# A change to a kernel

A Trainium2 kernel in raw Bass. Each change is traced through the code before it is run; then its result is given, and at the end why.

## The inputs

From the reference program:

~~~python
kernel_name = 'mk_gnn_resnorm_d1_gnn_r64_535133'
_drawn_inputs = setup_inputs
def setup_inputs(seed: int=0):
    np.random.seed(seed)
    _w = jnp.asarray
    def _rec_inputs():
        import jax
        import jax.numpy as jnp
        _gk = jax.random.key(seed)
        x = -0.0002117 + 1 * jax.random.normal(jax.random.fold_in(_gk, 1), (100000, 256), jnp.float32)
        src = jax.random.randint(jax.random.fold_in(_gk, 2), (25000,), 0, 100000, jnp.int32)
        dst = jax.random.randint(jax.random.fold_in(_gk, 3), (25000,), 0, 100000, jnp.int32)
        _o = jnp.argsort(dst, stable=True)
        src = src[_o]
        dst = dst[_o]
        return (x, src, dst)
    x, src, dst = _rec_inputs()
    def _L0_gnn_setup():
        import jax, jax.numpy as jnp
        import numpy as np
        N_NODES = 100000
        N_EDGES = 25000
        D_FEAT = 256
        HIDDEN = 256
        OUT = 256
        def _glorot(key, shape):
            fan_in, fan_out = shape
            lim = np.sqrt(6.0 / (fan_in + fan_out))
            return jax.random.uniform(key, shape, jnp.float32, -lim, lim)
        def _sage_conv(x, src, dst, W_l, b_l, W_r):
            msgs = x[src]
            agg = jax.ops.segment_sum(msgs, dst, num_segments=N_NODES)
            deg = jax.ops.segment_sum(jnp.ones((src.shape[0],), x.dtype), dst, num_segments=N_NODES)
            mean = agg / jnp.maximum(deg, 1.0)[:, None]
            return mean @ W_l + b_l + x @ W_r
        key = jax.random.key(seed)
        ks = jax.random.split(key, 8)
        x = jax.random.normal(ks[0], (N_NODES, D_FEAT), jnp.float32)
        edge_index = jax.random.randint(ks[1], (2, N_EDGES), 0, N_NODES, jnp.int64)
        return {'x': x, 'edge_index': edge_index, 'W1_l': _glorot(ks[2], (D_FEAT, HIDDEN)), 'b1': jnp.zeros((HIDDEN,), jnp.float32), 'W1_r': _glorot(ks[3], (D_FEAT, HIDDEN)), 'W2_l': _glorot(ks[4], (HIDDEN, HIDDEN)), 'b2': jnp.zeros((HIDDEN,), jnp.float32), 'W2_r': _glorot(ks[5], (HIDDEN, HIDDEN)), 'W3': _glorot(ks[6], (HIDDEN, OUT)), 'b3': jnp.zeros((OUT,), jnp.float32)}
    _L0_gnn_all = _L0_gnn_setup()
    _L0_gnn_in = {k: v for k, v in _L0_gnn_all.items() if k in ('W1_l', 'b1', 'W1_r', 'W2_l', 'b2', 'W2_r', 'W3', 'b3')}
    del _L0_gnn_all
    return {'x': x, 'src': src, 'dst': dst, 'L0_gnn_W1_l': _L0_gnn_in['W1_l'], 'L0_gnn_b1': _L0_gnn_in['b1'], 'L0_gnn_W1_r': _L0_gnn_in['W1_r'], 'L0_gnn_W2_l': _L0_gnn_in['W2_l'], 'L0_gnn_b2': _L0_gnn_in['b2'], 'L0_gnn_W2_r': _L0_gnn_in['W2_r'], 'L0_gnn_W3': _L0_gnn_in['W3'], 'L0_gnn_b3': _L0_gnn_in['b3']}
def setup_inputs(seed=0):
    import zlib
    import numpy as np
    out = dict(_drawn_inputs(seed))
    spreads = {'L0_gnn_b1': (0.0, 0.1), 'L0_gnn_b2': (0.0, 0.1), 'L0_gnn_b3': (0.0, 0.1)}
    factors = {}
    for name, (base, spread) in spreads.items():
        noise = np.random.default_rng([zlib.crc32(name.encode()), seed]).standard_normal(out[name].shape)
        drawn = base * np.exp(spread * noise) if base else spread * noise
        out[name] = jnp.asarray(drawn.astype(out[name].dtype))
    for name, factor in factors.items():
        out[name] = (out[name] * factor).astype(out[name].dtype)
    return out
~~~

## The kernel

This version passes the check below. Parts that the changes do not touch are left out, as marked.

~~~python
from contextlib import ExitStack
import concourse.bass as bass
from concourse import mybir
P = 128
S = 4
G = S * P
U = 4
EPS = 1e-5
FAR = 1 << 20
def build(nc, x, src, dst, W1_l, b1, W1_r, W2_l, b2, W2_r, W3, b3, out):
    f32, f32r, i32 = mybir.dt.float32, mybir.dt.float32r, mybir.dt.int32
    ALU, ACT = mybir.AluOpType, mybir.ActivationFunctionType
    N, D = x.shape
    E = src.shape[0]
    K = D // P
    NG = -(-N // G)
    NI = NG // U
    NE = -(-E // G)
    EP = NE * G
    NT = EP // P
    Q = EP // 256
# ... lines 22 to 26 left out
    X1R, X2R, X3, X1L, X2L = range(5)
    with ExitStack() as ctx:
        def sb(name, shape, dt=f32):
            return ctx.enter_context(nc.sbuf_tensor(name, shape, dt))
        def pb(name):
            return ctx.enter_context(nc.psum_tensor(name, [P, K, G], f32))
        def sem(name):
            return ctx.enter_context(nc.semaphore(name))
# ... lines 35 to 38 left out
        ident = sb("ident", [P, P])
# ... lines 40 to 42 left out
        bias = sb("bias", [P, 2, K])
        b1_row = sb("b1_row", [P, D])
        b3_row = sb("b3_row", [P, D])
        eps = sb("eps", [P, 1])
        xn = sb("xn", [P, U, S, D])
        xb = sb("xb", [P, 2, S, D])
# ... lines 49 to 56 stand in the diff
        mv = sb("mv", [P, 2, S, 2])
        sd = sb("sd", [P, 2, S])
# ... lines 59 to 65 stand in the diff
        run = sb("run", [P, K, G])
        mean = sb("mean", [P, K, G])
        mean_hi = sb("mean_hi", [P, K, G], f32r)
        mean_lo = sb("mean_lo", [P, K, G], f32r)
        src_h = sb("src_h", [P, S, D])
        dst_h = sb("dst_h", [P, S, D])
        xdb = sb("xdb", [P, S, D])
        idx = sb("idx", [P, 3, NT], i32)
        own = sb("own", [P, NT], i32)
        base = sb("base", [P, NT], i32)
        slots = sb("slots", [P, NT], i32)
        h_row = sb("h_row", [P, NT], i32)
# ... lines 78 to 85 stand in the diff
        e_f = y[:, :, :, :].rearrange("p a s d -> p (a s) d")[:, 0:4]
        p_src, p_dst, p_prev, p_next = (e_f[0:Q, n] for n in range(4))
        e_w = y[:, :, :, :].rearrange("p a s d -> p (a s) d")
        same, seg_last, count, whole = (e_w[0:Q, n] for n in range(4, 8))
        e_idx = o[:, :, :, :].rearrange("p a s d -> p (a s) d")[:, 0:3]
        tr = o[:, :, :, :].rearrange("p a s d -> p (a s d)")[:, 768:1152].rearrange("p (n c) -> p n c", n=3)
        ones = o[:, :, :, :].rearrange("p a s d -> p (a s d)")[:, 1152:1408]
        rdeg = o[:, :, :, :].rearrange("p a s d -> p (a s d)")[:, 1408:1664]
        rows3 = o[:, :, :, :].rearrange("p a s d -> p (a s d)")[:, 1664:2048].rearrange("p (n c) -> p n c", n=3)
        w_in, b_in, made, cleared, e_in = (sem(n) for n in ("w_in", "b_in", "made", "cleared", "e_in"))
        w_hi_ok, w_ok, prep, turned_pre, idx_ok = (sem(n) for n in ("w_hi_ok", "w_ok", "prep", "turned_pre", "idx_ok"))
        seg_out, fill_out = sem("seg_out"), sem("fill_out")
        x_in = [sem(f"x_in{u}") for u in range(U)]
        y_out = [sem(f"y_out{b}") for b in range(2)]
        xt_ps, xhi_ok, xlo_ok = sem("xt_ps"), sem("xhi_ok"), sem("xlo_ok")
        l_ps = [sem("l1_ps"), sem("l2_ps")]
        l3_ps = sem("l3_ps")
        hf_ok = [sem("h1f_ok"), sem("h2f_ok")]
        hhi_ok = [sem("h1hi_ok"), sem("h2hi_ok")]
        hlo_ok = [sem("h1lo_ok"), sem("h2lo_ok")]
        xb_ok, y_ok, stats_ok, mv_ok, sd_ok, rs_ok, nb_ok, o_ok = (sem(n) for n in (
# ... lines 107 to 113 stand in the diff
        src_out, dst_out, xdb_out = sem("src_out"), sem("dst_out"), sem("xdb_out")
        stage_ok, tab_out, slot_in, slots_ok = (sem(n) for n in ("stage_ok", "tab_out", "slot_in", "slots_ok"))
        row_ok = sem("row_ok")
        c_hs_in = [sem(f"c_hs_in{b}") for b in range(2)]
        c_hd_in = [sem(f"c_hd_in{b}") for b in range(2)]
        c_xb_in = [sem(f"c_xb_in{b}") for b in range(2)]
        c_seg_in = [sem(f"c_seg_in{b}") for b in range(2)]
        c_out = [sem(f"c_out{b}") for b in range(2)]
        c_hs_ps, c_hd_ps, c_l2_ps, c_l3_ps = (sem(n) for n in (
            "c_hs_ps", "c_hd_ps", "c_l2_ps", "c_l3_ps"))
        c_hs_ok, c_hdhi_ok, c_hdlo_ok, c_run_ok, c_mean_ok, c_mhi_ok, c_mlo_ok = (sem(n) for n in (
            "c_hs_ok", "c_hdhi_ok", "c_hdlo_ok", "c_run_ok", "c_mean_ok", "c_mhi_ok", "c_mlo_ok"))
        c_hf_ok, c_hhi_ok, c_hlo_ok, c_y_ok, c_stats_ok, c_mv_ok, c_sd_ok, c_rs_ok, c_nb_ok, c_o_ok = (sem(n) for n in (
            "c_hf_ok", "c_hhi_ok", "c_hlo_ok", "c_y_ok", "c_stats_ok", "c_mv_ok", "c_sd_ok", "c_rs_ok", "c_nb_ok", "c_o_ok"))
        def after(eng, s, value):
            if not (isinstance(value, int) and value <= 0):
                eng.wait_ge(s, value)
        def rows(t, g):
            first = min(g * G, N - G) if isinstance(g, int) else g * G
            return t[bass.ds(first, G), :].rearrange("(p s) d -> p s d", s=S)
# ... lines 134 to 136 left out
        def passes(eng, body):
            body(0, True, False)
            with eng.Fori(1, NI - 1) as i:
                body(i, False, False)
            body(NI - 1, False, True)
# ... lines 142 to 155 left out
        def _(sp):
# ... lines 157 to 171 left out
            sp.wait_ge(prep, PREP_RDEG)
            for h in range(2):
                sp.dma_start(seg_tab[:, 0, h * 256:(h + 1) * 256], same[h:Q:2, :]).then_inc(seg_out, 16)
                sp.dma_start(seg_tab[:, 1, h * 256:(h + 1) * 256], rdeg[h:Q:2, :]).then_inc(seg_out, 16)
            sp.wait_ge(seg_out, 64)
            def store(g, b):
                sp.wait_ge(o_ok, g + 1)
                sp.dma_start(rows(out, g), o[:, b]).then_inc(y_out[b], 16)
            def edge_store(i, u):
                if u == 0:
# ... lines 182 to 212 stand in the diff
            sp.wait_ge(mean_ok, NI)
            sp.wait_ge(xb_ok, NG)
            sp.wait_ge(xt_ps, NG * K)
            def load(j, b):
                after(sp, c_hd_ps, (j - 1) * K)
                sp.dma_start(xn[:, 2 + b], slots_of(h_tab, j)).then_inc(c_hd_in[b], 16)
                after(sp, c_mean_ok, j - 1)
# ... lines 220 to 235 stand in the diff
                    load(j + 2, b)
                if left:
# ... lines 238 to 240 left out
        def _(pool):
            staged = pool.alloc_register("staged")
            pool.reg_mov(staged, 1)
            def wait_staged():
                pool.wait_ge(stage_ok, pool.snap(staged, min_val=1, max_val=10 * NE))
# ... lines 246 to 287 left out
            def look_up(m):
# ... lines 289 to 293 left out
                nc.gpsimd.tensor_copy(t_stage[:, 0], idx[:, 0, bass.ds(m * S, S)]).then_inc(stage_ok, 1)
# ... lines 295 to 299 left out
            def batch(i, half, phase):
                if phase == 0 or (phase == 1 and half == 0):
# ... lines 302 to 324 stand in the diff
                        pool.wait_ge(xd_in, 16 * S * (i + 1))
                        after(pool, xdb_out, 16 * i)
                        nc.gpsimd.tensor_tensor(xdb[:, :, :], xe[:, 1],
                                                b3_row[:, :].unsqueeze(1).to_broadcast([P, S, D]), ALU.add).then_inc(xdb_ok, 1)
                        batch(i, 0, phase)
                    if u == 1 and not last:
                        gather(i + 1, 0, xs_ps, xs_in)
                    if u == 2 and not last:
                        gather(i + 1, 1, xd_ps, xd_in)
                    if u == (1 if last else 3):
                        batch(i, 1, phase)
# ... lines 336 to 339 left out
            body(0, True, False, 0)
            with pool.Fori(1, MIDDLE) as i:
                body(i, False, False, 0)
            body(MIDDLE, False, False, 1)
# ... lines 344 to 353 stand in the diff
            pool.wait_ge(xt_ps, NG * K)
            def fetch(j, b):
                after(pool, c_hs_in[b], 0 if isinstance(j, int) and j < 2 else slot_use(j - 2, b, 16 * S))
                after(pool, c_hs_ps, (j - 1) * K)
# ... lines 358 to 363 left out
            def scatter(j, b):
                after(pool, c_out[b], 0 if isinstance(j, int) and j < 2 else slot_use(j - 2, b, 16 * S))
                nc.gpsimd.tensor_copy(c_stage[:, b, 1], idx[:, 2, bass.ds(j * S, S)]).then_inc(stage_ok, 1)
                wait_staged()
                pool.wait_ge(c_o_ok, pool.snap(scattered, min_val=1, max_val=NE))
# ... lines 369 to 371 left out
                        out=out, out_offset=bass.IndirectOffsetOnAxis(ap=c_stage[:, b, 1, s:s + 1], axis=0),
                        in_=o[:, b, s], in_offset=None, bounds_check=N - 1, oob_is_err=False).then_inc(c_out[b], 16)
# ... lines 374 to 382 stand in the diff
                if left > 1:
                    fetch(j + 2, b)
# ... lines 385 to 396 left out
        def _(act):
# ... lines 398 to 400 left out
            act.dma_start(e_int[QF:Q, 0, 0:QR], src[FULL:E].rearrange("(a j) -> a j", a=1)).then_inc(e_in, 16)
            act.dma_start(e_int[0:QF, 1], dst[0:FULL].rearrange("(q j) -> q j", j=256)).then_inc(e_in, 16)
            act.dma_start(e_int[QF:Q, 1, 0:QR], dst[FULL:E].rearrange("(a j) -> a j", a=1)).then_inc(e_in, 16)
            act.dma_start(e_int[0:1, 2, 1:256], dst[0:255].rearrange("(a j) -> a j", a=1)).then_inc(e_in, 16)
            act.dma_start(e_int[1:QF, 2], dst[255:FULL - 1].rearrange("(q j) -> q j", j=256)).then_inc(e_in, 16)
            act.dma_start(e_int[QF:Q, 2, 0:QR + 1], dst[FULL - 1:E].rearrange("(a j) -> a j", a=1)).then_inc(e_in, 16)
            act.dma_start(e_int[0:QF, 3], dst[1:FULL + 1].rearrange("(q j) -> q j", j=256)).then_inc(e_in, 16)
# ... lines 408 to 482 stand in the diff
                act.wait_ge(c_mv_ok, j + 1)
                nc.scalar.activation(sd[:, b], mv[:, b, :, 1], ACT.Sqrt, bias=eps[:, :]).then_inc(c_sd_ok, 1)
            def finish_edges(j, b):
                after(act, c_out[b], 0 if isinstance(j, int) and j < 2 else slot_use(j - 2, b, 16 * S))
                act.wait_ge(c_nb_ok, j + 1)
                for s in range(S):
# ... lines 489 to 495 stand in the diff
                if left:
# ... lines 497 to 500 left out
                if left:
# ... lines 502 to 508 stand in the diff
                    finish_edges(j - 2, b)
# ... lines 510 to 515 left out
        def _(dve):
            done = [0]
            def link(ins):
                done[0] += 1
                ins.then_inc(prep, 1)
                dve.wait_ge(prep, done[0])
# ... lines 522 to 532 left out
            link(nc.vector.tensor_tensor_scan(count, same, ones[0:Q, :], 0.0, ALU.mult, ALU.add))
            link(nc.vector.tensor_tensor_scan(whole, same, ones[0:Q, :], 1.0, ALU.mult, ALU.mult))
            link(nc.vector.tensor_copy(tr[0:Q, 0, 0:1], count[:, 255:256]))
            link(nc.vector.tensor_copy(tr[0:Q, 1, 0:1], whole[:, 255:256]))
            assert done[0] == PREP_ENDS
            dve.wait_ge(turned_pre, 1)
# ... lines 539 to 578 stand in the diff
            def averages(g, b, stats_s, mv_s):
# ... lines 580 to 582 left out
            def aggregate(b, mv_s):
                for s in range(S):
                    ins = nc.vector.bn_aggr(mv[:, b, s], stats[:, s])
                ins.then_inc(mv_s, 1)
            def factors(g, b, sd_s, rs_s, nb_s):
                dve.wait_ge(sd_s, g + 1)
# ... lines 589 to 662 stand in the diff
            nc.vector.memset(run[:, :, G - 1:G], 0.0).then_inc(c_run_ok, K)
            def scan(j, b, k):
                if k == 0:
                    dve.wait_ge(c_seg_in[b], slot_use(j, b))
                dve.wait_ge(c_hs_ok, j * K + k + 1)
                dve.wait_ge(c_run_ok, j * K + k + 1)
                nc.vector.tensor_tensor_scan(run[:, k], seg_of(b)[:, 0:G], h_full[:, 0, k], run[:, k, G - 1:G], ALU.mult, ALU.add)\
                    .then_inc(c_run_ok, 1)
            def means(j, b):
                dve.wait_ge(c_run_ok, (j + 2) * K)
                after(dve, c_mhi_ok, j)
                nc.vector.tensor_tensor(mean[:, :, :], run[:, :, :], seg_of(b)[:, G:2 * G].unsqueeze(1).to_broadcast([P, K, G]), ALU.mult)\
# ... lines 675 to 681 stand in the diff
                nc.vector.tensor_tensor(xt_lo[:, b], mean[:, :, :], xt_hi[:, b].bitcast(f32), ALU.subtract).then_inc(c_mlo_ok, 1)
            def low_second(j, b, k):
                dve.wait_ge(c_hhi_ok, j * K + k + 1)
                nc.vector.tensor_tensor(h_lo[:, b, k], h_full[:, 1, k], h_hi[:, b, k].bitcast(f32), ALU.subtract).then_inc(c_hlo_ok, 1)
# ... lines 686 to 692 stand in the diff
            def factors_edges(j, b):
# ... lines 694 to 731 left out
        def _(pe):
            def turn(ps, rows_of, k):
                for s in range(S):
                    ins = nc.tensor.transpose(ps[:, k, s * P:(s + 1) * P], rows_of[:, s, k * P:(k + 1) * P], ident[:, :])
                return ins
            def columns(parts, ps, m):
                first = True
                for w, hi, lo in parts:
                    for k in range(K):
                        for wx, a in ((w_hi, hi), (w_lo, hi), (w_hi, lo)):
                            end = k == K - 1 and a is lo and w == parts[-1][0]
                            ins = nc.tensor.matmul(ps[:, m], wx[:, w, k, m * P:(m + 1) * P], a[:, k], start=first, stop=end)
                            first = False
                return ins
            def by_rows(parts, ps, s):
                first = True
                for w, hi, lo in parts:
                    for k in range(K):
                        for a, wx in ((hi, w_hi), (hi, w_lo), (lo, w_hi)):
                            end = k == K - 1 and a is lo and w == parts[-1][0]
                            ins = nc.tensor.matmul(ps[:, s // 2, s % 2 * D:(s % 2 + 1) * D], a[:, k, s * P:(s + 1) * P],
# ... lines 753 to 862 stand in the diff
                    last_layer(j, b, c_hlo_ok, c_y_ok, c_l3_ps)
# ... lines 864 to 867 left out
PREP_RDEG = 18
# ... lines 869 to 889 left out
~~~

## The check

Each version is built for the chip and then run in the instruction-level simulator with its race detector on. The run must end, and the outputs must be finite and agree with the reference within bounds. A version can fail by a data race, a semaphore race, a deadlock, NaN or inf, wrong values, a read of memory that it has not written, or a refusal by the build. The simulator fills memory that was never written with NaN and refuses most reads of bytes that still belong to an earlier tile.

## Change 1, to the kernel above

~~~diff
--- before.py
+++ after.py
@@ -49,8 +49,8 @@
         xt_hi = sb("xt_hi", [P, 2, K, G], f32r)
         xt_lo = sb("xt_lo", [P, 2, K, G], f32r)
         h_full = sb("h_full", [P, 2, K, G])
-        h_hi = sb("h_hi", [P, 2, K, G], f32r)
-        h_lo = sb("h_lo", [P, 2, K, G], f32r)
+        h_hi = sb("h_hi", [P, 3, K, G], f32r)
+        h_lo = sb("h_lo", [P, 3, K, G], f32r)
         y = sb("y", [P, 2, S, D])
         o = sb("o", [P, 2, S, D])
         stats = sb("stats", [P, S, 6])
@@ -59,7 +59,6 @@
         rs = sb("rs", [P, 2, S])
         nb = sb("nb", [P, 2, S])
         xe = sb("xe", [P, 2, S, D])
-        xe_full = sb("xe_full", [P, 2, K, G])
         xe_hi = sb("xe_hi", [P, 2, K, G], f32r)
         xe_lo = sb("xe_lo", [P, 2, K, G], f32r)
         seg = sb("seg", [P, 2, G])
@@ -78,8 +77,7 @@
         e_stage = sb("e_stage", [P, 2, S], i32)
         t_stage = sb("t_stage", [P, 3, S], i32)
         c_stage = sb("c_stage", [P, 2, 2, S], i32)
-        ps_x, ps_h1, ps_h2, ps_y = pb("ps_x"), pb("ps_h1"), pb("ps_h2"), pb("ps_y")
-        ps_h = [ps_h1, ps_h2]
+        pair = [pb(f"pair{n}") for n in range(4)]
         pre = h_full[:, :, :, :].rearrange("p a k g -> p (a k g)")
         e_int = pre[0:Q, 0:1024].bitcast(i32).rearrange("p (a j) -> p a j", a=4)
         fill = pre[:, 1024:1824].bitcast(i32)
@@ -107,7 +105,6 @@
             "xb_ok", "y_ok", "stats_ok", "mv_ok", "sd_ok", "rs_ok", "nb_ok", "o_ok"))
         xs_in, xd_in, seg_in = sem("xs_in"), sem("xd_in"), sem("seg_in")
         xs_ps, xd_ps, src_ps, dst_ps = sem("xs_ps"), sem("xd_ps"), sem("src_ps"), sem("dst_ps")
-        xsf_ok, xdf_ok = sem("xsf_ok"), sem("xdf_ok")
         xshi_ok, xdhi_ok, mhi_ok = sem("xshi_ok"), sem("xdhi_ok"), sem("mhi_ok")
         run_ok, mean_ok, xs_ok, xd_ok, mlo_ok = (sem(n) for n in ("run_ok", "mean_ok", "xs_ok", "xd_ok", "mlo_ok"))
         src_ok, dst_ok, xdb_ok = sem("src_ok"), sem("dst_ok"), sem("xdb_ok")
@@ -182,31 +179,38 @@
                     sp.wait_ge(xdb_ok, i + 1)
                     sp.dma_start(slots_of(xdb_tab, i), xdb[:, :, :]).then_inc(xdb_out, 16)
                 if u == 2:
-                    sp.wait_ge(src_ok, (i + 1) * K)
+                    sp.wait_ge(src_ok, i + 1)
                     sp.dma_start(slots_of(h_tab, i, EP), src_h[:, :, :]).then_inc(src_out, 16)
                 if u == 3:
-                    sp.wait_ge(dst_ok, (i + 1) * K)
+                    sp.wait_ge(dst_ok, i + 1)
                     sp.dma_start(slots_of(h_tab, i), dst_h[:, :, :]).then_inc(dst_out, 16)
             def body(i, first, last):
                 for u in range(U):
                     g = i * U + u
-                    if not first:
-                        sp.wait_ge(xt_ps, (g - U + 1) * K)
-                        sp.wait_ge(xb_ok, g - U + 1)
-                        sp.dma_start(xn[:, u], rows(x, g)).then_inc(x_in[u], 16)
-                    if not first:
-                        store(g - U, u % 2)
-                        edge_store(i - 1, u)
-                    if u == 1:
+                    if not last:
+                        sp.wait_ge(xt_ps, (g + 1) * K)
+                        sp.wait_ge(xb_ok, g + 1)
+                        sp.dma_start(xn[:, u], rows(x, g + U)).then_inc(x_in[u], 16)
+                    if u == 0:
                         after(sp, mean_ok, i)
                         sp.dma_start(seg[:, :, :].rearrange("p a g -> p (a g)"),
                                      seg_tab[bass.ds(i, 1), :, :].rearrange("j a g -> j (a g)").to_broadcast([P, 2 * G]))\
                             .then_inc(seg_in, 16)
-            passes(sp, body)
-            store(NG - U, 0)
-            edge_store(NE - 1, 0)
-            edge_store(NE - 1, 2)
+                    if u == 1:
+                        edge_store(i, 0)
+                    if u == 3:
+                        edge_store(i, 2)
+                    if u == 0 and not first:
+                        edge_store(i - 1, 3)
+                    if not (first and u < 2):
+                        store(g - 2, u % 2)
+            body(0, True, False)
+            with sp.Fori(1, NI - 2) as i:
+                body(i, False, False)
+            body(NI - 2, False, False)
+            body(NI - 1, False, True)
             edge_store(NE - 1, 3)
+            store(NG - 2, 0)
             sp.wait_ge(dst_out, 16 * NE)
             sp.wait_ge(src_out, 16 * NE)
             sp.wait_ge(xdb_out, 16 * NE)
@@ -220,16 +224,13 @@
                 sp.dma_start(seg_of(b), seg_tab[bass.ds(j, 1), :, :].rearrange("j a g -> j (a g)").to_broadcast([P, 2 * G]))\
                     .then_inc(c_seg_in[b], 16)
             def load_x(j, b):
-                after(sp, c_y_ok, (j - 1) * K)
+                after(sp, c_y_ok, j - 1)
                 sp.dma_start(xb[:, b], slots_of(xdb_tab, j)).then_inc(c_xb_in[b], 16)
             load(0, 0)
             sp.wait_ge(c_hs_in[0], 16 * S)
             load(1, 1)
-            store(NG - 3, 1)
-            sp.wait_ge(y_ok, NG * K)
+            sp.wait_ge(y_ok, NG)
             load_x(0, 0)
-            store(NG - 2, 0)
-            sp.wait_ge(y_out[0], 16 * (NG // 2))
             store(NG - 1, 1)
             def step(j, b, left):
                 if left > 1:
@@ -302,23 +303,14 @@
                     note_slots(i * 2 + half)
                 else:
                     look_up(i * 2 + half - HALF)
-            def normalise(b):
-                for s in range(S):
-                    ins = nc.gpsimd.tensor_scalar(o[:, b, s], y[:, b, s], rs[:, b, s:s + 1], nb[:, b, s:s + 1], ALU.mult, ALU.add)
-                ins.then_inc(o_ok, 1)
             def body(i, first, last, phase):
                 for u in range(U):
                     g = i * U + u
                     b = u % 2
-                    after(pool, nb_ok, g - 1)
-                    if not first:
-                        pool.wait_ge(y_out[b], 8 * (g - 2 - b))
                     pool.wait_ge(x_in[u], 16 * (i + 1))
-                    after(pool, y_ok, (g - 1) * K)
+                    after(pool, y_ok, g - 1)
                     nc.gpsimd.tensor_tensor(xb[:, b], xn[:, u],
                                             b3_row[:, :].unsqueeze(1).to_broadcast([P, S, D]), ALU.add).then_inc(xb_ok, 1)
-                    if not (first and u < 2):
-                        normalise(b)
                     if last and u == 2:
                         keep_slots(NE - 1)
                     if u == 0:
@@ -344,10 +336,6 @@
             with pool.Fori(MIDDLE + 1, NI - 1) as i:
                 body(i, False, False, 2)
             body(NI - 1, False, True, 2)
-            def normalise_last(g, b):
-                pool.wait_ge(nb_ok, g + 1)
-                pool.wait_ge(y_out[b], 16 * (NG // 2 - 1))
-                normalise(b)
             pool.wait_ge(row_ok, 1)
             pool.wait_ge(src_out, 16 * NE)
             pool.wait_ge(dst_out, 16 * NE)
@@ -374,9 +362,7 @@
             scattered = pool.alloc_register("scattered")
             pool.reg_mov(scattered, 1)
             fetch(0, 0)
-            normalise_last(NG - 2, 0)
             fetch(1, 1)
-            normalise_last(NG - 1, 1)
             for b in range(2):
                 pool.wait_ge(y_out[b], 16 * (NG // 2))
             def step(j, b, left):
@@ -408,75 +394,74 @@
             act.dma_start(e_int[QF:Q, 3, 0:QR - 1], dst[FULL + 1:E].rearrange("(a j) -> a j", a=1)).then_inc(e_in, 16)
             act.wait_ge(w_in, 80)
             nc.scalar.copy(w_hi[:, :, :, :], w_raw[:, :, :, :]).then_inc(w_hi_ok, 1)
-            def evac_x(g, b):
-                for k in range(K):
-                    act.wait_ge(xt_ps, g * K + k + 1)
-                    nc.scalar.copy(xt_hi[:, b, k], ps_x[:, k]).then_inc(xhi_ok, 1)
-            def evac_h(g, n):
+            def high_x(g, b, ps):
+                act.wait_ge(xt_ps, (g + 1) * K)
+                nc.scalar.copy(xt_hi[:, b], ps[:, :, :]).then_inc(xhi_ok, 1)
+            def high_h(g, n, h, ps):
                 for k in range(K):
                     act.wait_ge(l_ps[n], g * K + k + 1)
-                    nc.scalar.activation(h_full[:, n, k], ps_h[n][:, k], ACT.Relu, bias=bias[:, n, k:k + 1]).then_inc(hf_ok[n], 1)
-                    act.wait_ge(hf_ok[n], g * K + k + 1)
-                    nc.scalar.copy(h_hi[:, n, k], h_full[:, n, k]).then_inc(hhi_ok[n], 1)
+                    after(act, hlo_ok[n], g)
+                    nc.scalar.activation(h_full[:, n, k], ps[:, k], ACT.Relu, bias=bias[:, n, k:k + 1]).then_inc(hf_ok[n], 1)
+                act.wait_ge(hf_ok[n], (g + 1) * K)
+                nc.scalar.copy(h_hi[:, h], h_full[:, n]).then_inc(hhi_ok[n], 1)
             def deviation(g, b):
                 act.wait_ge(mv_ok, g + 1)
                 nc.scalar.activation(sd[:, b], mv[:, b, :, 1], ACT.Sqrt, bias=eps[:, :]).then_inc(sd_ok, 1)
-            def edges(i, u):
+            def normalise(g, b):
+                act.wait_ge(nb_ok, g + 1)
+                after(act, y_out[b], 8 * (g - b))
+                for s in range(S):
+                    ins = nc.scalar.activation(o[:, b, s], y[:, b, s], ACT.Identity, bias=nb[:, b, s:s + 1], scale=rs[:, b, s:s + 1])
+                ins.then_inc(o_ok, 1)
+            def edges(i, u, ps):
                 if u == 0:
-                    for k in range(K):
-                        act.wait_ge(xs_ps, i * K + k + 1)
-                        after(act, run_ok, i * K)
-                        after(act, xs_ok, i)
-                        nc.scalar.copy(xe_full[:, 0, k], ps_x[:, k]).then_inc(xsf_ok, 1)
+                    act.wait_ge(xs_ps, (i + 1) * K)
+                    nc.scalar.copy(xe_hi[:, 0], ps[:, :, :]).then_inc(xshi_ok, 1)
                 if u == 1:
-                    for k in range(K):
-                        act.wait_ge(xd_ps, i * K + k + 1)
-                        after(act, xd_ok, i)
-                        nc.scalar.copy(xe_full[:, 1, k], ps_x[:, k]).then_inc(xdf_ok, 1)
+                    act.wait_ge(xd_ps, (i + 1) * K)
+                    nc.scalar.copy(xe_hi[:, 1], ps[:, :, :]).then_inc(xdhi_ok, 1)
                 if u == 2:
                     act.wait_ge(mean_ok, i + 1)
                     nc.scalar.copy(mean_hi[:, :, :], mean[:, :, :]).then_inc(mhi_ok, 1)
-            def edge_parts(i, u):
-                if u == 0:
-                    act.wait_ge(xsf_ok, (i + 1) * K)
-                    nc.scalar.copy(xe_hi[:, 0], xe_full[:, 0]).then_inc(xshi_ok, 1)
-                if u == 1:
-                    act.wait_ge(xdf_ok, (i + 1) * K)
-                    nc.scalar.copy(xe_hi[:, 1], xe_full[:, 1]).then_inc(xdhi_ok, 1)
-            evac_x(0, 0)
+            high_x(0, 0, pair[2])
             act.wait_ge(b_in, 96)
             act.wait_ge(cleared, 8)
             act.wait_ge(prep, PREP_IDX)
             act.wait_ge(fill_out, 16)
+            high_h(0, 0, 0, pair[0])
+            high_x(1, 1, pair[3])
             def body(i, first, last):
                 for u in range(U):
                     g = i * U + u
-                    evac_h(g, 0)
-                    edges(i, u)
+                    if not (last and u >= 2):
+                        high_x(g + 2, u % 2, pair[u])
                     if not (first and u < 2):
                         deviation(g - 2, u % 2)
-                    if not (last and u == U - 1):
-                        evac_x(g + 1, (u + 1) % 2)
-                    evac_h(g, 1)
-                    edge_parts(i, u)
+                    if not (last and u == 3):
+                        high_h(g + 1, 0, (u + 1) % 2, pair[(u + 1) % 4])
+                    edges(i, u, pair[(u + 2) % 4])
+                    if not (first and u < 2):
+                        normalise(g - 2, u % 2)
+                    high_h(g, 1, 2, pair[u])
                 if last:
-                    deviation(NG - 2, 0)
-                    deviation(NG - 1, 1)
+                    for n in (NG - 2, NG - 1):
+                        deviation(n, n % 2)
+                        normalise(n, n % 2)
             passes(act, body)
             def front(j, b):
                 for k in range(K):
                     act.wait_ge(c_hs_ps, j * K + k + 1)
-                    nc.scalar.activation(h_full[:, 0, k], ps_x[:, k], ACT.Relu).then_inc(c_hs_ok, 1)
+                    nc.scalar.activation(h_full[:, 0, k], pair[0][:, k], ACT.Relu).then_inc(c_hs_ok, 1)
                 for k in range(K):
                     act.wait_ge(c_hd_ps, j * K + k + 1)
-                    nc.scalar.activation(xe_hi[:, b, k], ps_h1[:, k], ACT.Relu).then_inc(c_hdhi_ok, 1)
+                    nc.scalar.activation(xe_hi[:, b, k], pair[1][:, k], ACT.Relu).then_inc(c_hdhi_ok, 1)
             def mean_high(j, b):
                 act.wait_ge(c_mean_ok, j + 1)
                 nc.scalar.copy(xt_hi[:, b], mean[:, :, :]).then_inc(c_mhi_ok, 1)
             def second(j, b, k):
                 after(act, c_hlo_ok, (j - 1) * K + k + 1)
                 act.wait_ge(c_l2_ps, j * K + k + 1)
-                nc.scalar.activation(h_full[:, 1, k], ps_h2[:, k], ACT.Relu, bias=bias[:, 1, k:k + 1]).then_inc(c_hf_ok, 1)
+                nc.scalar.activation(h_full[:, 1, k], pair[2][:, k], ACT.Relu, bias=bias[:, 1, k:k + 1]).then_inc(c_hf_ok, 1)
                 act.wait_ge(c_hf_ok, j * K + k + 1)
                 nc.scalar.copy(h_hi[:, b, k], h_full[:, 1, k]).then_inc(c_hhi_ok, 1)
             def deviation_edges(j, b):
@@ -489,7 +474,7 @@
                     ins = nc.scalar.activation(o[:, b, s], y[:, b, s], ACT.Identity, bias=nb[:, b, s:s + 1], scale=rs[:, b, s:s + 1])
                 ins.then_inc(c_o_ok, 1)
             act.wait_ge(dst_out, 16 * NE)
-            act.wait_ge(hlo_ok[1], NG * K)
+            act.wait_ge(hlo_ok[1], NG)
             front(0, 0)
             mean_high(0, 0)
             def step(j, b, left):
@@ -502,7 +487,6 @@
                     mean_high(j + 1, 1 - b)
                 second(j, b, 1)
                 if isinstance(j, int) and j == 0:
-                    act.wait_ge(o_ok, NG)
                     for n in range(2):
                         act.wait_ge(y_out[n], 16 * (NG // 2))
                 if not (isinstance(j, int) and j < 2):
@@ -539,40 +523,39 @@
             for n in range(3):
                 for h in range(2):
                     c = (2 * n + h) * P
-                    nc.vector.tensor_copy(idx[:, n, h:NT:2], ps_h2[:, c // G, c % G:c % G + Q]).then_inc(idx_ok, 1)
+                    nc.vector.tensor_copy(idx[:, n, h:NT:2], pair[1][:, c // G, c % G:c % G + Q]).then_inc(idx_ok, 1)
             dve.wait_ge(turned_pre, 2)
-            link(nc.vector.tensor_copy(rows3[0:1, 0:2], ps_y[0:1, 0, 0:256].rearrange("p (n c) -> p n c", n=2)))
+            link(nc.vector.tensor_copy(rows3[0:1, 0:2], pair[3][0:1, 0, 0:256].rearrange("p (n c) -> p n c", n=2)))
             link(nc.vector.tensor_tensor_scan(rows3[0:1, 2, 0:Q], rows3[0:1, 1, 0:Q], rows3[0:1, 0, 0:Q], 0.0, ALU.mult, ALU.add))
             link(nc.vector.tensor_copy(tr[0:1, 2, 1:Q], rows3[0:1, 2, 0:Q - 1]))
             assert done[0] == PREP_CARRY
             dve.wait_ge(w_hi_ok, 1)
             nc.vector.tensor_tensor(w_lo[:, X1R], w_raw[:, X1R], w_hi[:, X1R].bitcast(f32), ALU.subtract).then_inc(w_ok, 1)
-            def low_x(g, b):
-                for k in range(K):
-                    dve.wait_ge(xhi_ok, g * K + k + 1)
-                    nc.vector.tensor_tensor(xt_lo[:, b, k], ps_x[:, k], xt_hi[:, b, k].bitcast(f32), ALU.subtract).then_inc(xlo_ok, 1)
-            low_x(0, 0)
+            def low_x(g, b, ps):
+                dve.wait_ge(xhi_ok, g + 1)
+                nc.vector.tensor_tensor(xt_lo[:, b], ps[:, :, :], xt_hi[:, b].bitcast(f32), ALU.subtract).then_inc(xlo_ok, 1)
+            def low_h(g, n, h):
+                dve.wait_ge(hhi_ok[n], g + 1)
+                nc.vector.tensor_tensor(h_lo[:, h], h_full[:, n], h_hi[:, h].bitcast(f32), ALU.subtract).then_inc(hlo_ok[n], 1)
+            low_x(0, 0, pair[2])
             nc.vector.tensor_tensor(w_lo[:, X1R + 1:], w_raw[:, X1R + 1:], w_hi[:, X1R + 1:].bitcast(f32), ALU.subtract).then_inc(w_ok, 1)
             dve.wait_ge(turned_pre, 3)
-            link(nc.vector.tensor_copy(rows3[:, 1, 0:1], ps_y[:, 0, 0:1]))
+            link(nc.vector.tensor_copy(rows3[:, 1, 0:1], pair[3][:, 0, 0:1]))
             link(nc.vector.scalar_tensor_tensor(count, whole, rows3[0:Q, 1, 0:1], count, ALU.mult, ALU.add))
             link(nc.vector.reciprocal(rdeg[0:Q, :], count))
             assert done[0] == PREP_RDEG
             dve.wait_ge(cleared, 7)
-            def low_h(g, n):
-                for k in range(K):
-                    dve.wait_ge(hhi_ok[n], g * K + k + 1)
-                    nc.vector.tensor_tensor(h_lo[:, n, k], h_full[:, n, k], h_hi[:, n, k].bitcast(f32), ALU.subtract).then_inc(hlo_ok[n], 1)
-            def residual(g, b, l3, y_s):
-                for k in range(K):
-                    dve.wait_ge(l3, g * K + k + 1)
-                    nc.vector.tensor_tensor(y[:, b, 2 * k:2 * k + 2].rearrange("p s d -> p (s d)"), ps_y[:, k],
-                                            xb[:, b, 2 * k:2 * k + 2].rearrange("p s d -> p (s d)"), ALU.add).then_inc(y_s, 1)
+            low_h(0, 0, 0)
+            low_x(1, 1, pair[3])
+            def residual(g, b, l3, y_s, ps):
+                dve.wait_ge(l3, (g + 1) * K)
+                nc.vector.tensor_tensor(y[:, b].rearrange("p s d -> p (s d)"), ps[:, :, :].rearrange("p k g -> p (k g)"),
+                                        xb[:, b].rearrange("p s d -> p (s d)"), ALU.add).then_inc(y_s, 1)
             def moments(g, b, y_s, stats_s, mv_s):
                 sums(g, b, y_s, stats_s)
                 averages(g, b, stats_s, mv_s)
             def sums(g, b, y_s, stats_s):
-                dve.wait_ge(y_s, (g + 1) * K)
+                dve.wait_ge(y_s, g + 1)
                 for s in range(S):
                     ins = nc.vector.bn_stats(stats[:, s], y[:, b, s])
                 ins.then_inc(stats_s, 1)
@@ -589,74 +572,62 @@
                 nc.vector.reciprocal(rs[:, b], sd[:, b]).then_inc(rs_s, 1)
                 dve.wait_ge(rs_s, g + 1)
                 nc.vector.scalar_tensor_tensor(nb[:, b], mv[:, b, :, 0], -1.0, rs[:, b], ALU.mult, ALU.mult).then_inc(nb_s, 1)
-            def residual_rows(g, b):
+            def residual_rows(g, b, ps):
                 dve.wait_ge(xb_ok, g + 1)
                 after(dve, o_ok, g - 1)
-                residual(g, b, l3_ps, y_ok)
+                residual(g, b, l3_ps, y_ok, ps)
             def moments_rows(g, b):
                 moments(g, b, y_ok, stats_ok, mv_ok)
             def factors_rows(g, b):
                 factors(g, b, sd_ok, rs_ok, nb_ok)
-            def edges(i, u):
-                if u == 2:
-                    after(dve, src_out, 16 * i)
-                    for k in range(K):
-                        dve.wait_ge(src_ps, i * K + k + 1)
-                        nc.vector.tensor_tensor(src_h[:, 2 * k:2 * k + 2], ps_x[:, k].rearrange("p (s d) -> p s d", s=2),
-                                                b1_row[:, :].unsqueeze(1).to_broadcast([P, 2, D]), ALU.add).then_inc(src_ok, 1)
-                if u == 3:
-                    after(dve, dst_out, 16 * i)
-                    for k in range(K):
-                        dve.wait_ge(dst_ps, i * K + k + 1)
-                        nc.vector.tensor_tensor(dst_h[:, 2 * k:2 * k + 2], ps_x[:, k].rearrange("p (s d) -> p s d", s=2),
-                                                b1_row[:, :].unsqueeze(1).to_broadcast([P, 2, D]), ALU.add).then_inc(dst_ok, 1)
-            def edge_parts(i, u):
+            def edges(i, u, ps):
                 if u == 0:
+                    dve.wait_ge(xshi_ok, i + 1)
+                    nc.vector.tensor_tensor(xe_lo[:, 0], ps[:, :, :], xe_hi[:, 0].bitcast(f32), ALU.subtract).then_inc(xs_ok, 1)
                     dve.wait_ge(seg_in, 16 * (i + 1))
                     for k in range(K):
-                        dve.wait_ge(xsf_ok, i * K + k + 1)
                         after(dve, run_ok, (i - 1) * K + k + 1)
-                        nc.vector.tensor_tensor_scan(run[:, k], seg[:, 0], xe_full[:, 0, k], run[:, k, G - 1:G], ALU.mult, ALU.add)\
+                        nc.vector.tensor_tensor_scan(run[:, k], seg[:, 0], ps[:, k], run[:, k, G - 1:G], ALU.mult, ALU.add)\
                             .then_inc(run_ok, 1)
                 if u == 1:
-                    dve.wait_ge(xshi_ok, i + 1)
-                    nc.vector.tensor_tensor(xe_lo[:, 0], xe_full[:, 0], xe_hi[:, 0].bitcast(f32), ALU.subtract).then_inc(xs_ok, 1)
+                    dve.wait_ge(xdhi_ok, i + 1)
+                    nc.vector.tensor_tensor(xe_lo[:, 1], ps[:, :, :], xe_hi[:, 1].bitcast(f32), ALU.subtract).then_inc(xd_ok, 1)
                     dve.wait_ge(run_ok, (i + 1) * K)
                     nc.vector.tensor_tensor(mean[:, :, :], run[:, :, :], seg[:, 1:2].to_broadcast([P, K, G]), ALU.mult).then_inc(mean_ok, 1)
                 if u == 2:
-                    dve.wait_ge(xdhi_ok, i + 1)
-                    nc.vector.tensor_tensor(xe_lo[:, 1], xe_full[:, 1], xe_hi[:, 1].bitcast(f32), ALU.subtract).then_inc(xd_ok, 1)
+                    after(dve, src_out, 16 * i)
+                    dve.wait_ge(src_ps, (i + 1) * K)
+                    nc.vector.tensor_tensor(src_h[:, :, :], ps[:, :, :].rearrange("p k (s d) -> p (k s) d", s=2),
+                                            b1_row[:, :].unsqueeze(1).to_broadcast([P, S, D]), ALU.add).then_inc(src_ok, 1)
                     dve.wait_ge(mhi_ok, i + 1)
                     nc.vector.tensor_tensor(mean_lo[:, :, :], mean[:, :, :], mean_hi[:, :, :].bitcast(f32), ALU.subtract).then_inc(mlo_ok, 1)
+                if u == 3:
+                    after(dve, dst_out, 16 * i)
+                    dve.wait_ge(dst_ps, (i + 1) * K)
+                    nc.vector.tensor_tensor(dst_h[:, :, :], ps[:, :, :].rearrange("p k (s d) -> p (k s) d", s=2),
+                                            b1_row[:, :].unsqueeze(1).to_broadcast([P, S, D]), ALU.add).then_inc(dst_ok, 1)
             def body(i, first, last):
                 for u in range(U):
                     g = i * U + u
-                    if u == 2:
-                        edges(i, u)
-                    low_h(g, 0)
+                    if not (last and u >= 2):
+                        low_x(g + 2, u % 2, pair[u])
                     if not (first and u < 2):
                         factors_rows(g - 2, u % 2)
-                    if u == 3:
-                        edges(i, u)
-                    if not (last and u == U - 1):
-                        low_x(g + 1, (u + 1) % 2)
-                    if u == 2:
-                        edge_parts(i, u)
+                    if not (last and u == 3):
+                        low_h(g + 1, 0, (u + 1) % 2)
+                    edges(i, u, pair[(u + 2) % 4])
                     if first and u == 1:
                         dve.wait_ge(seg_out, 64)
                     if not (first and u == 0):
-                        residual_rows(g - 1, (u + 1) % 2)
-                    if u < 2:
-                        edge_parts(i, u)
+                        residual_rows(g - 1, (u + 1) % 2, pair[(u + 3) % 4])
+                        moments_rows(g - 1, (u + 1) % 2)
+                    low_h(g, 1, 2)
                     if last and u == 2:
                         dve.wait_ge(slots_ok, NE)
                         nc.vector.tensor_tensor(h_row[:, :], slots[:, :], base[:, :], ALU.min).then_inc(row_ok, 1)
-                    low_h(g, 1)
-                    if not (first and u == 0):
-                        moments_rows(g - 1, (u + 1) % 2)
                 if last:
                     factors_rows(NG - 2, 0)
-                    residual_rows(NG - 1, 1)
+                    residual_rows(NG - 1, 1, pair[3])
                     moments_rows(NG - 1, 1)
                     factors_rows(NG - 1, 1)
             passes(dve, body)
@@ -675,7 +646,7 @@
                     .then_inc(c_mean_ok, 1)
             def low_dst(j, b, k):
                 dve.wait_ge(c_hdhi_ok, j * K + k + 1)
-                nc.vector.scalar_tensor_tensor(xe_lo[:, b, k], ps_h1[:, k], 0.0, xe_hi[:, b, k].bitcast(f32), ALU.max, ALU.subtract)\
+                nc.vector.scalar_tensor_tensor(xe_lo[:, b, k], pair[1][:, k], 0.0, xe_hi[:, b, k].bitcast(f32), ALU.max, ALU.subtract)\
                     .then_inc(c_hdlo_ok, 1)
             def mean_low(j, b):
                 dve.wait_ge(c_mhi_ok, j + 1)
@@ -686,7 +657,7 @@
             def residual_edges(j, b):
                 dve.wait_ge(c_xb_in[b], slot_use(j, b))
                 after(dve, c_o_ok, j - 1)
-                residual(j, b, c_l3_ps, c_y_ok)
+                residual(j, b, c_l3_ps, c_y_ok, pair[3])
                 sums(j, b, c_y_ok, c_stats_ok)
             def averages_edges(j, b):
                 averages(j, b, c_stats_ok, c_mv_ok)
@@ -753,110 +724,125 @@
                                                    wx[:, w, k], start=first, stop=end)
                             first = False
                 return ins
-            def turn_rows(i, u, g):
+            def turn_rows(i, u, ps):
                 pe.wait_ge(x_in[u], 16 * (i + 1))
                 for k in range(K):
-                    turn(ps_x, xn[:, u], k).then_inc(xt_ps, 1)
+                    turn(ps, xn[:, u], k).then_inc(xt_ps, 1)
+            def first_layer(b, ps):
+                for m in range(K):
+                    columns([(X1R, xt_hi[:, b], xt_lo[:, b])], ps, m).then_inc(l_ps[0], 1)
+            def second_layer(h, ps):
+                for m in range(K):
+                    columns([(X2R, h_hi[:, h], h_lo[:, h])], ps, m).then_inc(l_ps[1], 1)
+            def third_layer(g, ps):
+                pe.wait_ge(hlo_ok[1], g + 1)
+                for s in range(S):
+                    ins = by_rows([(X3, h_hi[:, 2], h_lo[:, 2])], ps, s)
+                    if s % 2:
+                        ins.then_inc(l3_ps, 1)
             pe.wait_ge(cleared, 3)
-            turn_rows(0, 0, 0)
+            turn_rows(0, 0, pair[2])
             pe.wait_ge(cleared, 5)
             pe.wait_ge(prep, PREP_IDX)
             for c in range(6):
-                ins = nc.tensor.transpose(ps_h2[:, c // S, c % S * P:(c % S + 1) * P], e_idx[:, c // 2, c % 2 * P:(c % 2 + 1) * P], ident[:, :])
+                ins = nc.tensor.transpose(pair[1][:, c // S, c % S * P:(c % S + 1) * P], e_idx[:, c // 2, c % 2 * P:(c % 2 + 1) * P], ident[:, :])
             ins.then_inc(turned_pre, 1)
             pe.wait_ge(prep, PREP_ENDS)
             for n in range(2):
-                ins = nc.tensor.transpose(ps_y[:, 0, n * P:(n + 1) * P], tr[:, n], ident[:, :])
+                ins = nc.tensor.transpose(pair[3][:, 0, n * P:(n + 1) * P], tr[:, n], ident[:, :])
             ins.then_inc(turned_pre, 1)
             pe.wait_ge(prep, PREP_CARRY)
-            nc.tensor.transpose(ps_y[:, 0, 0:P], tr[:, 2], ident[:, :]).then_inc(turned_pre, 1)
+            nc.tensor.transpose(pair[3][:, 0, 0:P], tr[:, 2], ident[:, :]).then_inc(turned_pre, 1)
             pe.wait_ge(w_ok, 1)
-            def last_layer(g, b, low_ok, y_s, l3):
-                pe.wait_ge(low_ok, (g + 1) * K)
-                for s in range(S):
-                    if s % 2 == 0:
-                        after(pe, y_s, (g - 1) * K + s // 2 + 1)
-                    ins = by_rows([(X3, h_hi[:, b], h_lo[:, b])], ps_y, s)
-                    if s % 2:
-                        ins.then_inc(l3, 1)
-            def edges(i, u):
+            pe.wait_ge(xlo_ok, 1)
+            first_layer(0, pair[0])
+            pe.wait_ge(prep, PREP_RDEG)
+            turn_rows(0, 1, pair[3])
+            pe.wait_ge(idx_ok, 6)
+            pe.wait_ge(w_ok, 2)
+            def edges(i, u, ps):
                 xs, xd = (xe_hi[:, 0], xe_lo[:, 0]), (xe_hi[:, 1], xe_lo[:, 1])
                 if u == 0:
                     pe.wait_ge(xs_in, 16 * S * (i + 1))
                     for k in range(K):
-                        turn(ps_x, xe[:, 0], k).then_inc(xs_ps, 1)
+                        turn(ps, xe[:, 0], k).then_inc(xs_ps, 1)
                 if u == 1:
                     pe.wait_ge(xd_in, 16 * S * (i + 1))
                     for k in range(K):
-                        turn(ps_x, xe[:, 1], k).then_inc(xd_ps, 1)
+                        turn(ps, xe[:, 1], k).then_inc(xd_ps, 1)
                 if u == 2:
                     pe.wait_ge(xs_ok, i + 1)
                     for s in range(S):
-                        ins = by_rows([(X1R, *xs)], ps_x, s)
+                        ins = by_rows([(X1R, *xs)], ps, s)
                         if s % 2:
                             ins.then_inc(src_ps, 1)
                 if u == 3:
                     pe.wait_ge(mlo_ok, i + 1)
                     pe.wait_ge(xd_ok, i + 1)
                     for s in range(S):
-                        ins = by_rows([(X1R, *xd), (X1L, mean_hi, mean_lo)], ps_x, s)
+                        ins = by_rows([(X1R, *xd), (X1L, mean_hi, mean_lo)], ps, s)
                         if s % 2:
                             ins.then_inc(dst_ps, 1)
-            def ps_x_free(i, u):
+            def edges_left(i, u):
                 if u == 0:
-                    pe.wait_ge(xsf_ok, (i + 1) * K)
+                    after(pe, dst_ok, i)
                 if u == 1:
-                    pe.wait_ge(xdf_ok, (i + 1) * K)
+                    pe.wait_ge(xs_ok, i + 1)
+                    pe.wait_ge(run_ok, (i + 1) * K)
                 if u == 2:
-                    pe.wait_ge(src_ok, (i + 1) * K)
+                    pe.wait_ge(xd_ok, i + 1)
                 if u == 3:
-                    pe.wait_ge(dst_ok, (i + 1) * K)
+                    pe.wait_ge(src_ok, i + 1)
             def body(i, first, last):
                 for u in range(U):
                     g = i * U + u
-                    pe.wait_ge(xlo_ok, (g + 1) * K)
-                    after(pe, hf_ok[0], g * K)
-                    for m in range(K):
-                        columns([(X1R, xt_hi[:, u % 2], xt_lo[:, u % 2])], ps_h1, m).then_inc(l_ps[0], 1)
-                    edges(i, u)
+                    if not (last and u >= 2):
+                        pe.wait_ge(hf_ok[0], (g + 1) * K)
+                        turn_rows(i + (u + 2) // U, (u + 2) % U, pair[u])
+                    if not (last and u == 3):
+                        pe.wait_ge(xlo_ok, g + 2)
+                        edges_left(i, u)
+                        first_layer((u + 1) % 2, pair[(u + 1) % 4])
+                    after(pe, y_ok, g - 1)
+                    edges(i, u, pair[(u + 2) % 4])
                     if not (first and u == 0):
-                        last_layer(g - 1, 1, hlo_ok[1], y_ok, l3_ps)
-                    if not (last and u == U - 1):
-                        ps_x_free(i, u)
-                        turn_rows(i + (u + 1) // U, (u + 1) % U, g + 1)
-                    if first and u == 0:
-                        pe.wait_ge(w_ok, 2)
-                        pe.wait_ge(idx_ok, 6)
-                        pe.wait_ge(prep, PREP_RDEG)
-                    pe.wait_ge(hlo_ok[0], (g + 1) * K)
-                    after(pe, hf_ok[1], g * K)
-                    for m in range(K):
-                        columns([(X2R, h_hi[:, 0], h_lo[:, 0])], ps_h2, m).then_inc(l_ps[1], 1)
+                        third_layer(g - 1, pair[(u + 3) % 4])
+                    pe.wait_ge(hlo_ok[0], g + 1)
+                    if not (last and u >= 2):
+                        pe.wait_ge(xlo_ok, g + 3)
+                    second_layer(u % 2, pair[u])
                 if last:
-                    last_layer(NG - 1, 1, hlo_ok[1], y_ok, l3_ps)
+                    third_layer(NG - 1, pair[3])
             passes(pe, body)
-            pe.wait_ge(dst_ok, NE * K)
-            pe.wait_ge(hf_ok[1], NG * K)
+            def last_layer(g, b, low_ok, y_s, l3):
+                pe.wait_ge(low_ok, (g + 1) * K)
+                after(pe, y_s, g)
+                for s in range(S):
+                    ins = by_rows([(X3, h_hi[:, b], h_lo[:, b])], pair[3], s)
+                    if s % 2:
+                        ins.then_inc(l3, 1)
+            pe.wait_ge(src_ok, NE)
+            pe.wait_ge(dst_ok, NE)
             def turn_edges(j, b):
                 pe.wait_ge(c_hs_in[b], slot_use(j, b, 16 * S))
                 after(pe, c_hs_ok, j * K)
                 for k in range(K):
-                    turn(ps_x, xn[:, b], k).then_inc(c_hs_ps, 1)
+                    turn(pair[0], xn[:, b], k).then_inc(c_hs_ps, 1)
                 pe.wait_ge(c_hd_in[b], slot_use(j, b))
                 after(pe, c_hdlo_ok, j * K)
                 for k in range(K):
-                    turn(ps_h1, xn[:, 2 + b], k).then_inc(c_hd_ps, 1)
+                    turn(pair[1], xn[:, 2 + b], k).then_inc(c_hd_ps, 1)
             turn_edges(0, 0)
             def step(j, b, left):
                 if left:
                     turn_edges(j + 1, 1 - b)
                 if isinstance(j, int) and j == 0:
-                    pe.wait_ge(y_ok, NG * K)
+                    pe.wait_ge(y_ok, NG)
                 pe.wait_ge(c_mlo_ok, j + 1)
                 pe.wait_ge(c_hdlo_ok, (j + 1) * K)
                 after(pe, c_hf_ok, j * K)
                 for m in range(K):
-                    columns([(X2R, xe_hi[:, b], xe_lo[:, b]), (X2L, xt_hi[:, b], xt_lo[:, b])], ps_h2, m).then_inc(c_l2_ps, 1)
+                    columns([(X2R, xe_hi[:, b], xe_lo[:, b]), (X2L, xt_hi[:, b], xt_lo[:, b])], pair[2], m).then_inc(c_l2_ps, 1)
                 if not (isinstance(j, int) and j == 0):
                     last_layer(j - 1, 1 - b, c_hlo_ok, c_y_ok, c_l3_ps)
                 if not left:
~~~

### Trace

1. The diff in order.
- Buffers: `h_hi`, `h_lo` grow from 2 to 3 slots; `xe_full` goes (K=2, G=512).
- PSUM: `ps_x, ps_h1, ps_h2, ps_y` become `pair[0..3]`, each [P,2,512] f32 = 4 KiB, two banks, eight in all.
- Semaphores: `xsf_ok`, `xdf_ok` go. `src_ok`, `dst_ok`, `y_ok`, `xhi_ok`, `xlo_ok`, `hhi_ok`, `hlo_ok` count one per group instead of K.
- SP: loads x four groups ahead, stores g-2, edge stores move.
- Pool: `normalise` leaves; `xb` waits on `y_ok` only.
- ACT: takes `normalise`; `high_x`, `high_h`, `edges` reordered.
- DVE: whole-tile subtracts, scan directly from PSUM, new order.
- PE: pairs rotate; new waits. The edge phase uses `pair[0..3]` and `c_y_ok` semantics change.

2. Space. `h_hi`/`h_lo` add 4 KiB each per partition; `xe_full` frees 8 KiB. The net is zero. PSUM stays at eight banks.

3. Pair rotation for g=4i+u. x of g+2 is turned into pair[u], first layer of g+1 goes into pair[u+1], edges into pair[u+2], third layer of g-1 into pair[u+3], second layer of g into pair[u]. So group g uses: x in pair[(g-2)%4], first layer in pair[g%4], second layer in pair[g%4], third layer at step g+1 in pair[(g+1+3)%4]=pair[g%4]. At step u pair[u] first holds layer 1 of g, then x of g+2, then layer 2 of g.

4. PE waits at step g.
- x(g+2) into pair[u] waits `hf_ok[0] >= (g+1)K`, so ACT has read layer 1 of g.
- First layer g+1 into pair[u+1]: previous occupants are x of step g-3, then layers 2 and 3 of group g-3, and edges at step g-1 (pair[(u-1)+2]=pair[u+1]). `edges_left(i,u)` must cover the edges of step g-1: u=1 waits `xs_ok`, `run_ok`; u=2 `xd_ok`; u=3 `src_ok`; u=0 `dst_ok >= i`. All readers are covered: at u=0 edges ACT copy precedes `xs_ok`, and the scans finish at `run_ok`.
- Edges into pair[u+2] at step g: previous occupant is third layer of g-2 (pair[(g-2)%4]=pair[u+2]), read by residual g-2, so `y_ok >= g-1`. The line `after(pe, y_ok, g - 1)` closes it.
- Third layer g-1 into pair[u+3]: previous is second layer g-1, read by ACT into h_full; `hlo_ok[1] >= g` implies that. Closed.
- Second layer g into pair[u]: x(g+2) read by ACT and DVE, `xlo_ok >= g+3`. Closed. For the last u>=2, pair[u] held layer 1 of g; `hlo_ok[0] >= g+1` follows `hhi_ok`, `hf_ok`. Closed.

5. First trip of the prologue. x(0) in pair[2], layer 1 of 0 in pair[0], x(1) in pair[3]. Step 0: x(2) into pair[0], layer 1 of 1 into pair[1]; edges u=0 into pair[2]. pair[1] held the idx transposes; `idx_ok >= 6` precedes. pair[2] x(0) was released by `xlo_ok >= 1`. pair[3] transposes for prep were read before `PREP_RDEG`, waited before `turn_rows(0,1,pair[3])`. Step 1: edges u=1 go into pair[3] after x(1), and `xlo_ok >= 2` was waited in step 0. Layer 1 of 2 into pair[2] waits `xs_ok >= 1`, `run_ok >= 2`. Is `run_ok` pre-incremented? Its initial memset of `run` is in left-out lines; `after(dve, run_ok, (i-1)*K+k+1)` at i=1 asks k+1, so one increment per scan, no offset. Consistent.

6. SBUF operands. `xt_hi[b]` for g+2 written by ACT after `xt_ps >= (g+3)K`; the PE's reader of `xt_hi[g%2]` is first layer g, earlier in PE order than the transposes of g+2. The transposes follow `hf_ok[0] >= (g+1)K`, which means layer 1 of g completed. `h_hi[:, (g+1)%2]` is written by `high_h(g+1,0)` after layer 1 of g+1, while its earlier reader is second layer g-1, before it on the PE; TensorE matmuls complete in program order per the Trainium skill's TensorE page, so layer 1's semaphore covers it. `h_hi[:,2]` written after layer 2 of g, whose predecessor third layer g-1 is earlier. `h_full[:, n]` reuse waits `hlo_ok[n] >= g`; ACT's own copy precedes `hhi_ok` which precedes `hlo_ok`. For n=0 and g=0 h_full aliases `pre`; ACT waits `cleared`, `PREP_IDX`, `fill_out`, as before.

7. `xe_hi[0]` is rewritten at step 4(i+1) by `edges(i+1,0)` after `xs_ps`; src matmuls at u=2 precede on PE. `xe_lo[0]` likewise. `mean_hi` rewritten after `mean_ok >= i+1`; the PE's readers are the dst matmuls at u=3 of i-1. DVE writes `mean` at u=1 after `xdhi_ok`, after `xd_ps >= (i+1)K`, later on PE. `mean` was read by ACT before `mhi_ok`, which DVE waited. `mean_lo` the same. `xe_lo[1]` is covered too. `seg` reload waits `mean_ok >= i`, later than scans.

8. `xe` gathers: Pool's `gather(i+1,0,xs_ps,xs_in)` still waits on `xs_ps`. Pool's xdb at u==0 or so still reads `xe[:,1]` after `xd_in`, unchanged.

9. `y`, `o`, `stats`. Residual g waits `o_ok >= g-1`, so normalise g-2 has finished with y[b]. `mv[b]`: aggregate g writes; ACT's deviation g-2 read it (`sd_ok >= g-1`), DVE's nb read it earlier, and `factors_rows(g-1)` waits... at step g+1 DVE does factors g-1, then residual g and moments g in mv[g%2]; mv[g%2] was last read by factors g-2 at step g, whose `nb` is waited by ACT and then `o_ok >= g-1`, which DVE waited. Closed. `rs`, `nb` reuse: factors g-2 at step g writes rs[g%2], read by normalise g-4; DVE waited `o_ok >= g-3` at residual g-2. `sd` write by ACT deviation g-2: DVE reciprocal g-4 finished, since ACT waited `nb_ok`. Closed.

10. `y` and `o` alias prep buffers: `e_f`, `same`, `rdeg` in o[:] region 1408..1664 (slot 1's start at 1024), stored by SP into `seg_tab`. First y write waits `seg_out >= 64` by `first and u == 1`. First `o` write follows ACT wait `nb_ok >= 1`, after that. Closed.

11. Store counts. ACT `after(y_out[b], 8*(g-b))`: g=2,b=0 needs 16, store 0 done. Closed. At g=NG-1 needs 8(NG-2)=16(NG/2-1). Fine.

12. Deadlock trial. ACT step g: high_x(g+2) needs PE transposes; deviation g-2 needs `mv_ok >= g-1` from DVE step g-1; high_h(g+1,0) needs layer 1 of g+1; edges; normalise g-2; high_h(g,1). DVE step g: low_x(g+2), factors g-2 (needs ACT deviation g-2, before), low_h(g+1,0), edges, residual g-1 needs `o_ok >= g-2`, that is normalise g-3 in ACT step g-1. PE edges at step g wait `y_ok >= g-1`, residual g-2, DVE step g-1. At u=2 ACT edges wait `mean_ok >= i+1` from DVE u=1. PE edges u=2 wait `xs_ok` from u=0. DVE u=2 waits `src_ps` then `mhi_ok`; ACT gives that after high_h(g+1,0). PE u=3 waits `mlo_ok`. No cycle among engines.

13. SP order. body(i,u): x load g+4 waits `xt_ps >= (g+1)K`, `xb_ok >= g+1`; `seg(i)` at u=0 precedes DVE's scan; it sits behind x load for g=4i, where `xb_ok >= 4i+1` needs Pool `y_ok >= 4i-1`, residual 4i-2, DVE step 4i-1. DVE's seg use is at step 4i. Fine. edge_store(i,0) at u=1 waits `xdb_ok >= i+1`; Pool does it in body u==0. edge_store(i,2) at u=3 waits `src_ok` of step u=2. At last the x load is skipped and the rest runs. store(g-2) waits `o_ok >= g-1`, ACT step g. Store(NG-2), then store(NG-1,1) after `y_ok`. Initial x loads of groups 0..3 were always unrolled outside `if not first`, in left-out lines; the old first trip skipped loads, so they exist there. Pool `x_in[u] >= 16(i+1)` agrees. Loop range 1..NI-2, then NI-2, NI-1: each once. NG = 196, NI = 49.

14. Does x overwrite in the last group matter: `rows(x, g+U)` uses `min` only for an integer g; body(NI-2) is unrolled, so g+U reaches 195 as an integer. That is why NI-2 is peeled. Store: body(NI-1) g-2 up to 193, then 194, 195 integers. Overlap of group 195 on 194's rows in `out` writes 194 and 195 both to DRAM. 195's first row is 99488, 194's rows 99328..99839 overlap. Two DMAs unordered would race. Old code did `sp.wait_ge(y_out[0], 16 * (NG // 2))` between them; the diff removes it.

15. Is that removed wait replaced? After `store(NG - 2, 0)` SP waits `dst_out`, `src_out`, `xdb_out`, `mean_ok`, `xb_ok`, `xt_ps`, runs `load(0,0)`, `c_hs_in[0]`, `load(1,1)`, `y_ok >= NG`, `load_x`, `store(NG-1,1)`. `c_hs_in[0] >= 64` comes from Pool's fetch(0,0). Pool waits `y_out[b] >= 16*(NG//2)` only after `fetch(1, 1)`, so it does not order this. `store(NG-1)` waits `o_ok >= NG` from ACT normalise NG-1, whose wait is `y_out[1] >= 8*(194)`, slot 1 only. Nothing printed waits y_out[0]=1568 before the second store. The Trainium skill's DMA page says two DMAs through the same queue are not ordered in completion. Rows 99488..99839 are written by both. The values agree in mathematics, but the writes are unordered.

16. Remaining edge phase, briefly. `last_layer` there waits `c_y_ok >= g` with one increment each, and `load_x` uses `j-1`; consistent. PE `pair[2]`, `pair[3]` reuse is behind `y_ok >= NG`; `pair[0]`, `pair[1]` behind `src_ok`, `dst_ok`, though pair[0] and pair[1] last held groups 192 and 193, whose `y_ok >= NG-2` was waited at the last step. ACT `hlo_ok[1] >= NG` agrees with the new count.

17. Forecast. The rotation, counts and queue order hold on the printed lines. The one fault is the two final `out` stores over 352 shared rows with the y_out[0] wait removed; the race detector should report unordered DRAM writes.

Verdict before the run: it fails with a data race (chance of passing: 14 in 100).

### Result

The version failed with a data race.

~~~text
RaceCondition: Single-core race (core 0)
WRITE(out_0_dram) without proper synchronization with prior op WRITE(out_0_dram) that updates y_out0 to 1568, but this WRITE only waited on y_out0 >= 1552. Both are SDMA packets (numbered per (queue, engine) ring, over the whole run, in the order their producers registered them): prior is packets on HWDGE queue of SP (qSPDynamicHW) engines 0,1,2,3,4,5,6,7,8,9,10,11,12,13,14,15 (#602 on engine 0); current is packets on HWDGE queue of SP (qSPDynamicHW) engines 0,1,2,3,4,5,6,7,8,9,10,11,12,13,14,15 (#608 on engine 0): the two DMAs spray these bytes over their engines differently (or the simulator [cut]
Prior Instruction I-282 :  SP DMACopy wait:S[o_ok]>=195 out=[dt.float32@out_0_dram_set+25427968:[[1024, 128], [1, 1024]]] in=[dt.float32@o_set:[[2048, 128], [1, 1024]]] queue=qSPDynamicHW mode=Copy oob_is_err=True cce_op=AluOpType.bypass single_packet=False ant_dge_precooked=True  update:S[y_out0]+=16
Current Instruction I-297 :  SP DMACopy wait:S[o_ok]>=196 out=[dt.float32@out_0_dram_set+25468928:[[1024, 128], [1, 1024]]] in=[dt.float32@o_set+1024:[[2048, 128], [1, 1024]]] queue=qSPDynamicHW mode=Copy oob_is_err=True cce_op=AluOpType.bypass single_packet=False ant_dge_precooked=True  update:S[y_out1]+=16
~~~

## Trying a fix

Step 15 found this. `prior` is `store(NG - 2, 0)`, raising `y_out0` to 1568; `current` is `store(NG - 1, 1)`, whose covered count was 1552. The repair must restore the wait for 1568 between them; directly before the second store delays no earlier load.

~~~diff
--- before.py
+++ after.py
@@ -232,4 +232,5 @@
             sp.wait_ge(y_ok, NG)
             load_x(0, 0)
+            sp.wait_ge(y_out[0], 16 * (NG // 2))
             store(NG - 1, 1)
             def step(j, b, left):
~~~

Slot 0 receives 98 stores, so 98 * 16 = 1568 means that every byte of group 194 has landed before SP issues group 195. The wait cannot deadlock: the store that supplies the last 16 is already issued on SP and depends on nothing later. No space or other count changes. The remaining risk is a second fault in the edge phase that this race hid; the printed handoffs of `pair`, `y` and `xb` appear closed. Chance of passing: 88 in 100.

The patched version passed the check.

The run confirms that one wait for 1568 on `y_out[0]` closes the race, and the check found no second fault behind it; the patched version was not run on a chip. It cures the fault rather than quieting the check, because the second write now starts only after the first has landed. It gives up the overlap of the last two stores and holds back the SP loads issued after them; the rotation is kept.

## Why change 1 failed

The Trainium skill's DMA page gives the rule: two DMAs on one queue may finish their writes out of order, and the full completion count of the first, awaited before the second is issued, orders them. Before the change, SP held that wait between its last two stores.

On a chip. Harm is unlikely (not run): the starts differ by 160 rows, 40 whole partitions, so a shared row keeps its `s` and gets the same arithmetic from the same data.

The trace in hindsight. The forecast was right. Steps 14 and 15 decided it, and both hold.

Step 1 is false in "`xb` waits on `y_ok` only": Pool also keeps `pool.wait_ge(x_in[u], 16 * (i + 1))`. Step 16 is false in "pair[0] and pair[1] last held groups 192 and 193": the edge products of u = 2 and u = 3 in the last trip came after, into pair[0] and pair[1], so `src_ok` and `dst_ok` are the right guards.

Steps 5 and 13 leaned on left-out lines for the `run` setup and the first x loads; step 8 guessed at a position. The patched version's pass supports the rotation and the deadlock trial in the simulator.

To carry over. When stores are moved in a kernel whose last block is clamped to overlap the one before, check that the later store still waits for the earlier store's full completion count; sharing one DMA queue does not supply that order.
